# A change to a kernel

A Trainium2 kernel in raw Bass. Each change is traced through the code before it is run; then its result is given, and at the end why.

## The inputs

From the reference program:

~~~python
kernel_name = 'mk_gps_d2_gnn_r16_9a1049'
~~~

The reference program's inputs, by name, type and shape:

~~~text
x: float32 [3125, 256]
src: int32 [100000]
dst: int32 [100000]
edge_attr_128: float32 [100000, 128]
edge_type_8: int32 [100000]
node_type_4: int32 [3125]
L0_gnn_Wn: float32 [256, 256]
L0_gnn_bn: float32 [256]
L0_gnn_We: float32 [256, 128]
L0_gnn_be: float32 [256]
L0_gnn_attn: float32 [1, 1, 256]
L0_mix_w_qkv: float32 [768, 256, 5]
L0_mix_bn_gamma: float32 [768]
L0_mix_bn_beta: float32 [768]
L0_mix_w_dw: float32 [768, 1, 5]
L0_mix_w_pw: float32 [768, 32, 1]
L0_mix_w_res: float32 [256, 512, 1]
L0_mix_b_res: float32 [256]
L0_ffn_gate_w: float32 [256, 16]
L0_ffn_gate_b: float32 [16]
L0_ffn_w1: float32 [16, 256, 512]
L0_ffn_b1: float32 [16, 512]
L0_ffn_w2: float32 [16, 512, 256]
L0_ffn_b2: float32 [16, 256]
L0_ffn_gamma: float32 [256]
L0_ffn_beta: float32 [256]
L1_gnn_k_linears: float32 [4, 256, 256]
L1_gnn_q_linears: float32 [4, 256, 256]
L1_gnn_v_linears: float32 [4, 256, 256]
L1_gnn_a_linears: float32 [4, 256, 256]
L1_gnn_relation_att: float32 [8, 4, 64, 64]
L1_gnn_relation_msg: float32 [8, 4, 64, 64]
L1_gnn_relation_pri: float32 [8, 4]
L1_gnn_skip: float32 [4]
L1_mix_w_norm1: float32 [256]
L1_mix_w_qkv: float32 [256, 768]
L1_mix_w_out: float32 [256, 256]
L1_mix_b_out: float32 [256]
L1_mix_w_norm2: float32 [256]
L1_ffn_Wg: float32 [256, 8]
L1_ffn_bg: float32 [8]
L1_ffn_W1: float32 [8, 256, 512]
L1_ffn_b1: float32 [8, 512]
L1_ffn_W2: float32 [8, 512, 256]
L1_ffn_b2: float32 [8, 256]
~~~

## The kernel

This version passes the check below. Parts that the changes do not touch are left out, as marked.

~~~python
from contextlib import ExitStack
import math
import numpy as np
import concourse.bass as bass
from concourse import mybir
F32 = mybir.dt.float32
I32 = mybir.dt.int32
U32 = mybir.dt.uint32
BF16 = mybir.dt.bfloat16
I16 = mybir.dt.int16
ALU = mybir.AluOpType
ACT = mybir.ActivationFunctionType
X_AX = mybir.AxisListType.X
N = 3125
P = 125
NT = 25
D = 256
# ... lines 18 to 21 left out
NTI = EP // 512
NS = NTI + NT - 1
BS = 4
KVR = 11
CB = 4 * BS
NB = NS // BS
CH_DF, CH_DB, CH_CA, CH_CB, CH_OH, CHW = 0, 4 * CB + 4, 8 * CB + 8, 9 * CB + 8, 10 * CB + 8, 10 * CB + 8 + 2 * P
# ... lines 29 to 31 left out
RW = 260
HW = 258
KVF = 11
BIG = 1.0e30
PADN = 4000
MX = float(np.float32(0.99999))
T0 = float(0.5 * math.log((1.0 + MX) / (1.0 - MX)))
# ... lines 39 to 43 left out
        self.engine, self.done, self.n, self.seen = engine, done, 0, {}
    def wait_ge(self, *marks):
        for m in marks:
            if isinstance(m, list):
                self.wait_ge(*m)
            elif m is not None and self.seen.get(id(m[0]), 0) < m[1]:
                self.seen[id(m[0])] = m[1]
                self.engine.wait_ge(*m)
    def then_inc(self, inst):
        self.n += 1
        inst.then_inc(self.done, 1)
        return (self.done, self.n)
# ... lines 56 to 61 left out
    def then_inc(self, inst):
        self.n += 16
        inst.then_inc(self.landed, 16)
        return (self.landed, self.n)
# ... lines 66 to 68 left out
def build(nc, I, out):
    ctx = ExitStack()
    with ctx:
        def sem(name):
            return ctx.enter_context(nc.semaphore(name))
        vec, act, ten, gps, syn = nc.vector, nc.scalar, nc.tensor, nc.gpsimd, nc.sync
        V, A, T, G, S = (Engine(e, sem(s)) for e, s in ((vec, "vector_done"), (act, "scalar_done"), (ten, "tensor_done"),
                                                        (gps, "gpsimd_done"), (syn, "sync_done")))
        dmas = []
        def dma(name):
            dmas.append(Dma(sem(name)))
            return dmas[-1]
# ... lines 81 to 84 left out
        at = {}
# ... lines 86 to 122 left out
        bank = [ctx.enter_context(nc.psum_tensor(f"bank{i}", [128, 512], F32)) for i in range(8)]
# ... lines 124 to 126 left out
            def get(self, *dims, parts=128, dt=None):
                n = int(np.prod(dims))
                v = mem[0:parts, self.at:self.at + n]
                self.at += n
                assert self.at <= WIDE, self.at
                if dt is not None:
                    v = v.bitcast(dt)
                if len(dims) == 2:
                    v = v.rearrange("p (a b) -> p a b", b=dims[1])
                if len(dims) == 3:
                    v = v.rearrange("p (a b c) -> p a b c", b=dims[1], c=dims[2])
                return v
# ... lines 139 to 144 left out
        chain_d = dram("chain_d", [NB, CHW])
# ... lines 146 to 158 left out
        def rowb(ap, off, n, parts=128):
# ... lines 160 to 167 left out
        ident = top.get(128)
# ... lines 169 to 172 left out
        ones = top.get(128)
# ... lines 174 to 184 left out
        X = top.get(NT, D, parts=P)
# ... lines 186 to 208 left out
        def scalar_ln_end(t, dst, src):
            return A.then_inc(act.activation(dst[:, t, :], src[:, t, :], ACT.Identity, bias=mv[:, t, 0:1],
                                             scale=rstd[:, t:t + 1]))
        s2 = Arena(BASE)
        HQAT = s2.at
        HQ = s2.get(2, N)
# ... lines 215 to 228 left out
        def tables():
# ... lines 230 to 242 left out
            last = s1.get(NTI, parts=NT - 1)
# ... lines 244 to 323 left out
            def tensor_():
# ... lines 325 to 329 left out
                for kc in range(2):
                    tm = ten.matmul(bank[6][:, 1:2], attnCB[:, kc, :], WeB[:, kc, 128:129], start=kc == 0, stop=kc == 1)
# ... lines 332 to 346 left out
                for t in range(NT):
# ... lines 348 to 350 left out
                    for k in range(2):
                        tm = ten.matmul(bank[3 + t % 3][0:P, 0:D], XTb[t % 3][:, k, :], WnT[:, k, :], start=k == 0, stop=k == 1)
                    at["table", t] = T.then_inc(tm)
                    if 8 <= t < 16:
                        yield from turn_steps(t - 8)
            def vector_():
                at["ones", 0] = V.then_inc(vec.memset(ones, 1.0))
                V.wait_ge((yield "steps in", 0))
                V.then_inc(vec.tensor_copy(last, lastI))
                V.then_inc(vec.tensor_scalar(bound, pid[0:NT - 1, :], float(P), float(P), ALU.mult, ALU.add))
                V.wait_ge(V.now)
                V.then_inc(vec.tensor_scalar(last, last, bound[:, 0:1], None, ALU.is_lt))
                V.wait_ge(V.now)
                V.then_inc(vec.tensor_reduce(first, last, X_AX, ALU.add))
# ... lines 365 to 374 left out
                V.wait_ge((yield "ident", 0), V.now)
# ... lines 376 to 379 left out
                for k in range(2):
                    n = min(128, NS - 128 * k)
                    for w, of in ((0, TI), (1, JV)):
                        V.then_inc(vec.tensor_tensor_reduce(junk[:, 0:n], of[:, 128 * k:128 * k + n], ident[:, 0:n], 1.0, 0.0,
# ... lines 384 to 390 left out
                V.wait_ge((yield "weights", 0))
# ... lines 392 to 409 left out
                def norm(t):
# ... lines 411 to 441 left out
                def chain_rows():
# ... lines 443 to 458 left out
                    V.then_inc(vec.tensor_scalar(ch[:, CH_OH:CH_OH + P], iota[0:NB, 0:P], kf[:, 0:1], None, ALU.is_equal))
                    at["chain", 0] = V.then_inc(vec.tensor_scalar(ch[:, CH_OH + P:CH_OH + 2 * P], iota[0:NB, 0:P], kf[:, 0:1], None,
                                                                  ALU.not_equal))
                yield from norm(0)
                yield from norm(1)
                for t in range(NT):
                    if t + 2 < NT:
                        yield from norm(t + 2)
                    hp = HPb[t % 4]
                    V.wait_ge((yield "table", t), (yield "row stored", t - 4))
                    at["added", t] = V.then_inc(vec.tensor_tensor(hp[:, 0:D], bank[3 + t % 3][0:P, 0:D], bnB[0:P, :], ALU.add))
                    V.wait_ge(V.now)
                    at["row", t] = V.then_inc(vec.tensor_tensor_reduce(junk2, hp[:, 0:D], attnB[0:P, :], 1.0, 0.0, ALU.mult,
# ... lines 472 to 483 left out
        def tensor_slots(hot, NE):
            ten.matmul(bank[3][0:P, 0:NT * NE], tri[0:P, 0:P], hot, start=True, stop=True)
            return T.then_inc(ten.matmul(bank[4][0:P, 0:NT * NE], ones[0:P, 0:P], hot, start=True, stop=True))
# ... lines 487 to 490 left out
        def vector_slots(b, NE, nsl, groupI, summed):
# ... lines 492 to 508 left out
            V.then_inc(vec.tensor_tensor_scan(t0, ones[0:P, 0:NE], cnt_, 0.0, ALU.mult, ALU.add))
# ... lines 510 to 514 left out
            V.then_inc(vec.tensor_reduce(es, cmp_, X_AX, ALU.add))
            V.wait_ge(V.now)
            V.then_inc(vec.tensor_copy(groupI, es))
            V.then_inc(vec.tensor_tensor(slot, cum, tot, ALU.subtract))
            V.wait_ge(V.now)
            V.then_inc(vec.tensor_tensor(slot, slot, pre, ALU.add))
# ... lines 521 to 527 stand in the diff
            LAG = 8
            own = Arena(OWN)
            ring = [own.get(4, HW) for _ in range(KVF)]
            ea = [own.get(4, 128) for _ in range(3)]
            Mb = [own.get(4, P) for _ in range(2)]
# ... lines 533 to 542 stand in the diff
            eT = own.get(128)
            ex = [own.get(BS, 4) for _ in range(2)]
            cols = own.get(2)
            Rv = [own.get(1, parts=P) for _ in range(2)]
            sums, links = bank[0], bank[1]
            used = lambda v: v.rearrange("p (s x) -> p s x", s=BS)[:, :, 0:4]
            steps = lambda v: v.rearrange("p (s i) -> p s i", s=BS)
            def sync_graph():
                def features(g):
                    S.wait_ge((yield "logits", g - 3))
                    t = syn.value_load(REG[0:1, 1, g:g + 1], min_val=0, max_val=NTI - 1)
                    at["ea", g] = load_eat[g % 3].then_inc(
                        syn.dma_start(ea[g % 3].rearrange("p i e -> p (i e)"), I["eat"][bass.ds(t, 1), :, :].rearrange("a p e -> (a p) e")))
                def masks(n):
                    S.wait_ge((yield "shifted", n - 1), (yield "masks zero", 0))
                    for s in range(BS):
                        at["mask", n] = load_first_mask.then_inc(syn.dma_start(
                            mask[32 * s:32 * s + 4, :, :].rearrange("r a f -> r (a f)"),
# ... lines 561 to 567 stand in the diff
                    if g + 2 < NS:
                        yield from features(g + 2)
                    if g % BS == 2:
                        yield from masks(g // BS)
# ... lines 572 to 581 left out
            def tensor_graph():
                def logits(g):
# ... lines 584 to 591 left out
                    if s == 3:
                        T.wait_ge((yield "ratio out", n - 1))
                    for i in range(4):
                        ten.matmul(links[32 * s:32 * s + 32, 0:128], Wpad[:, 31 - i:63 - i], ea[g % 3][:, i, :], start=i == 0, stop=False)
                    at["logits", g] = T.then_inc(
                        ten.matmul(links[32 * s:32 * s + 4, 0:128], ring[g % KVF][:, :, D + 1], ident, start=False, stop=True))
                def turn_ends(n):
                    T.wait_ge((yield "scanned", n), (yield "ratio out", n - 1))
                    ten.transpose(links[0:1, 128:256], mx[:, 0:1], ident)
# ... lines 601 to 614 stand in the diff
                        tm = ten.matmul(sums[0:P, 0:D + 1], Mb[g % 2][:, k, :], ring[g % KVF][:, k, 0:D + 1], start=k == 0, stop=k == 3)
                    at["summed", g] = at["weighted sums", g] = T.then_inc(tm)
                for g in range(NS + LAG + 1):
                    n, s = g // BS - 1, g % BS
# ... lines 619 to 623 left out
                    if chained and s == 2:
                        yield from columns(n)
# ... lines 626 to 631 left out
            def scalar_graph():
                for g in range(NS + LAG):
                    n, s = g // BS - 1, g % BS
                    if s == 3 and 0 <= n < NB:
                        A.wait_ge((yield "shifted", n), (yield "gap", n))
                        act.activation(r1, r1, ACT.Exp)
                        at["exp", n] = A.then_inc(act.activation(eT, fw, ACT.Exp))
                    if s == 0 and 0 <= n - 1 < NB:
                        A.wait_ge((yield "weights", n - 1), (yield "weighted", BS * (n - 3) + BS - 1), (yield "added", BS * (n - 3)))
                        act.activation(ex[(n - 1) % 2], used(links[:, 128:256]), ACT.Copy)
                        at["ex", n - 1] = at["ratio out", n - 1] = A.then_inc(act.activation(Rv[(n - 1) % 2], links[0:P, 386:387], ACT.Copy))
                    k = g - LAG
                    if 0 <= k < NS:
                        A.wait_ge((yield "ex", k // BS), (yield "logits", k))
                        for i in range(4):
                            w = act.activation(ring[k % KVF][:, i, 0:D + 1], ring[k % KVF][:, i, 0:D + 1], ACT.Identity,
                                               scale=ex[k // BS % 2][:, k % BS, i:i + 1])
                        at["weighted", k] = A.then_inc(w)
                    yield
                    if s == 0 and 0 <= n < NB:
                        A.wait_ge((yield "logits", BS * n + BS - 1), (yield "shifted", n - 1))
                        at["logit rows", n] = A.then_inc(act.activation(zl, links[:, 0:128], ACT.Identity, bias=beC))
                    yield
            def vector_graph():
# ... lines 656 to 662 left out
                def carry(n):
                    V.then_inc(vec.tensor_copy(lf[:, 0:1], sf[:, CB:CB + 1]))
                    V.wait_ge((yield "ends", n), (yield "chain", n))
                    vec.tensor_copy(steps(lf[:, 1:CB + 1]), used(links[0:1, 256:384]))
                    V.then_inc(vec.tensor_copy(steps(lb[:, 0:CB]), used(links[0:1, 128:256])))
                    V.wait_ge(V.now)
                    vec.tensor_tensor_scan(sf, chain[:, CH_DF:CH_DF + CB + 1], lf, 0.0, ALU.add, ALU.max)
                    V.then_inc(vec.tensor_tensor_scan(sb[:, ::-1], chain[:, CH_DB:CH_DB + CB + 1][:, ::-1], lb[:, ::-1], 0.0, ALU.add, ALU.max))
                    V.wait_ge(V.now)
                    vec.tensor_tensor(used(cfr), steps(sf[:, 0:CB]), steps(chain[:, CH_CA:CH_CA + CB]), ALU.add)
                    at["carries", n] = V.then_inc(vec.tensor_tensor(used(cbr), steps(sb[:, 1:CB + 1]), steps(chain[:, CH_CB:CH_CB + CB]), ALU.add))
                    V.then_inc(vec.scalar_tensor_tensor(t1, sb[:, 0:1], chain[:, CH_CA:CH_CA + 1], lf[:, 0:1], ALU.add, ALU.max))
                    V.wait_ge(V.now, (yield "ratio row", n - 1))
                    at["gap", n] = V.then_inc(vec.tensor_tensor(r1, lf[:, 0:1], t1, ALU.subtract))
                def shift(n):
                    V.wait_ge((yield "columns", n))
                    V.then_inc(vec.tensor_copy(cols, links[:, 384:386]))
# ... lines 680 to 688 left out
                def add(g):
                    V.wait_ge((yield "summed", g), (yield "added", g - 1), (yield "ex", g // BS))
                    j = vec.value_load(REG[0:1, 0, g:g + 1], min_val=0, max_val=NT - 1)
                    a = acc[0:P, bass.ds(j, 1), 0:D + 1].rearrange("p a d -> p (a d)")
                    if g % BS == 0:
                        at["added", g] = V.then_inc(vec.scalar_tensor_tensor(a, a, Rv[g // BS % 2], sums[0:P, 0:D + 1], ALU.mult, ALU.add))
                    else:
# ... lines 696 to 704 stand in the diff
                        yield from one_hot(g - LAG)
                    yield
                    if 0 <= g - LAG - 2 < NS:
                        yield from add(g - LAG - 2)
                    yield
                    if s < 3 and 0 <= n < NB:
                        yield from (scan, carry, shift)[s](n)
                    yield
# ... lines 713 to 721 stand in the diff
            bsc = own.get(6)
            bbi = own.get(6)
            wres = own.get(4, D)
# ... lines 725 to 735 left out
            def vector_prepare():
# ... lines 737 to 750 left out
                V.then_inc(vec.tensor_reduce(slF, sm_.rearrange("p e t -> p t e"), X_AX, ALU.add))
# ... lines 752 to 763 left out
                V.then_inc(vec.tensor_scalar(spare, ones[:, 0:NTS], pid, float(NTS), ALU.mult, ALU.mult))
# ... lines 765 to 768 left out
            def scalar_mixer():
# ... lines 770 to 772 left out
                A.wait_ge((yield "pointwise zero", 0))
                for g in range(4):
                    at["mixer weights", 0] = load_m.then_inc(
                        act.dma_start(Wd[32 * g:32 * g + 32, :, 32 * g:32 * g + 32], I["w_pw"][g]))
                A.wait_ge((yield "mean over deviation", 0))
                for t in range(NT):
                    A.then_inc(act.activation(junk, X[:, t, :], ACT.Square, bias=nmr[:, t:t + 1],
                                              scale=rstd[:, t:t + 1], accum_out=ss[:, t:t + 1]))
                    A.wait_ge(A.now)
                at["row norm", 0] = A.then_inc(act.activation(ss, ss, ACT.Sqrt))
                A.wait_ge((yield "ratio", 0))
                at["log", 0] = A.then_inc(act.activation(r, r, ACT.Ln))
                yield
                def ball(t):
                    A.wait_ge((yield "log factor", 0), (yield "h0 turned", t - 3))
                    at["h0", t] = A.then_inc(act.activation(H0b[t % 3], X[:, t, :], ACT.Identity, bias=nmr[:, t:t + 1],
                                                            scale=fac[:, t:t + 1]))
# ... lines 790 to 794 left out
                for oc in range(6):
# ... lines 796 to 798 left out
                    at["deviation", oc] = A.then_inc(act.activation(bsc[:, oc:oc + 1], bsc[:, oc:oc + 1], ACT.Sqrt))
# ... lines 800 to 803 left out
                at["final norm", 0] = A.then_inc(act.activation(ss3, ss3, ACT.Sqrt))
                for m in range(NT):
                    A.wait_ge((yield "res", m), A.now)
                    A.then_inc(act.activation(junk, FX[:, m, :], ACT.Square, accum_out=ss4[:, m:m + 1]))
                yield
                A.wait_ge(A.now)
                at["out norm", 0] = A.then_inc(act.activation(ss4, ss4, ACT.Sqrt))
                A.wait_ge((yield "out norm floor", 0))
                at["tanh", 0] = A.then_inc(act.activation(f4, n4, ACT.Tanh))
                yield
            def tensor_mixer():
                yield
                for t in range(NT):
                    T.wait_ge((yield "h0", t), (yield "h0 out", t - 3))
                    for k in range(2):
                        tp = ten.transpose(bank[2 + t % 3][:, k * P:(k + 1) * P], H0b[t % 3][:, 128 * k:128 * k + 128], ident[0:P, 0:P])
# ... lines 820 to 825 left out
                for oc in range(6):
                    for b, (l0, n) in enumerate(BLK):
                        T.wait_ge((yield "conv out", k - 6))
                        for q in range(2):
                            tm = ten.matmul(bank[2 + k % 6][:, 0:n], Wc[:, q, 128 * oc:128 * oc + 128], HQ[:, q, l0:l0 + n],
                                            start=q == 0, stop=q == 1)
                        at["conv", k] = T.then_inc(tm)
                        k += 1
                        yield
                T.wait_ge((yield "conv out", 41))
# ... lines 836 to 839 left out
            def vector_mixer():
                at["pointwise zero", 0] = V.then_inc(vec.memset(Wd, 0.0))
                V.then_inc(vec.scalar_tensor_tensor(nmr, mv[:, :, 0], -1.0, rstd, ALU.mult, ALU.mult))
                at["mean over deviation", 0] = V.now
                V.wait_ge((yield "row norm", 0))
# ... lines 845 to 852 left out
                at["ratio", 0] = V.then_inc(vec.scalar_tensor_tensor(r, y, 1.0, r, ALU.add, ALU.mult))
# ... lines 854 to 887 left out
                for oc in range(6):
                    V.wait_ge(V.now)
                    for b, (l0, n) in enumerate(BLK):
                        V.wait_ge((yield "conv", k))
                        at["conv out", k] = V.then_inc(vec.bn_stats(bst[:, b, :], bank[2 + k % 6][:, 0:n]))
                        k += 1
                        yield
                    c1, c2 = bsc[:, oc:oc + 1], bbi[:, oc:oc + 1]
# ... lines 896 to 906 left out
                    at["batch norm", oc] = V.then_inc(vec.tensor_tensor(c2, bnb[:, oc:oc + 1], c2, ALU.subtract))
                V.wait_ge((yield "mixer weights", 0))
                for oc in range(6):
                    at["pointwise", 0] = V.then_inc(vec.tensor_scalar(Wd[:, oc, :], Wd[:, oc, :], wdwC[:, oc:oc + 1], None, ALU.mult))
                yield
                yield from alternate(vector_blocks(0), vector_blocks(1), 13)
                V.wait_ge((yield "final norm", 0))
# ... lines 914 to 917 left out
                V.then_inc(vec.scalar_tensor_tensor(f3, ss3, T0, f3, ALU.min, ALU.mult))
# ... lines 919 to 923 left out
                V.wait_ge((yield "out norm", 0))
                at["out norm floor", 0] = V.then_inc(vec.tensor_scalar(n4, ss4, 1e-15, None, ALU.max))
# ... lines 926 to 931 left out
                    V.then_inc(vec.scalar_tensor_tensor(X[:, m, :], FX[:, m, :], f4[:, m:m + 1], XL[:, m, :], ALU.mult, ALU.add))
                yield
            WHICH = ((0, 2, 4, 6, 8, 10, 12), (1, 3, 5, 7, 9, 11))
# ... lines 935 to 969 stand in the diff
                    for q in range(4):
                        A.wait_ge((yield "attended", z, 4 * m + q))
# ... lines 972 to 977 stand in the diff
                    yield
# ... lines 979 to 995 stand in the diff
                        for q in range(2):
# ... lines 997 to 1036 stand in the diff
                    yield
            def vector_blocks(z):
                SB, RD, nb, psn = SBs[z], RDs[z], nbs[z], bank[NORM[z]]
                V.wait_ge((yield "conv", 41))
                m = f = 0
                def factor(n, norm):
                    V.wait_ge(norm)
                    V.then_inc(vec.tensor_scalar(nb[0][:, 0:n], nb[0][:, 0:n], 1e-15, None, ALU.max))
                    V.wait_ge(V.now)
                    V.then_inc(vec.reciprocal(nb[1][:, 0:n], nb[0][:, 0:n]))
# ... lines 1047 to 1062 stand in the diff
                        at["pointwise out", z, 6 * m + oc] = V.then_inc(
# ... lines 1064 to 1073 stand in the diff
                        V.wait_ge(V.now)
                        V.then_inc(vec.tensor_scalar(r_, v, 1e-15, None, ALU.add))
                        yield
                        V.wait_ge(V.now)
# ... lines 1078 to 1088 left out
                        at["block out", z, m] = V.then_inc(vec.tensor_tensor(v, v, q, ALU.mult))
                        yield
                    V.wait_ge(V.now)
                    vs = attended(tb, SB, n)
                    for q in range(4):
                        V.wait_ge((yield "heads", z, 4 * m + q))
# ... lines 1095 to 1100 stand in the diff
                        V.then_inc(vec.tensor_copy(FX[:, tile, :], bank[FINAL[z]][0:P, 0:D]))
                        at["final out", z, f] = V.then_inc(
                            vec.tensor_copy(ss3[:, tile:tile + 1], bank[FINAL[z]][0:P, D:D + 1]))
                        f += 1
# ... lines 1105 to 1115 left out
        load_gate, load_b2, store_y = (dma(s) for s in ("load_gate", "load_b2", "store_y"))
        load_weight = [dma(f"load_weight{i}") for i in range(4)]
        gathered_y = [dma(f"gathered_y{i}") for i in range(4)]
        store_slot = [dma(f"store_slot{i}") for i in range(8)]
        load_pair = [dma(f"load_pair{i}") for i in range(4)]
        def experts(low, mid, high, NE, y, base, wall, b2, gw, gb, func, weighted, before, finish):
# ... lines 1122 to 1136 left out
            row = [high.get(5, 128, parts=P) for _ in range(2)]
# ... lines 1138 to 1157 left out
            def scalar_():
                load_gate.then_inc(act.dma_start(gwc, gw.rearrange("(k p) n -> p k n", p=128)))
                at["gate weights", 0] = load_gate.then_inc(act.dma_start(gbB, rowb(gb, 0, NE)))
                yield from before("scalar")
                A.wait_ge((yield "sums read", 0 if before is not no_sums else -1))
# ... lines 1163 to 1170 left out
                for s in range(nsl):
                    A.wait_ge((yield "first", s), (yield "second", s - 2))
                    h, b = hTb[s % 2], bank[2 + s % 3]
                    for c in range(4):
                        at["hidden", s] = A.then_inc(act.activation(h[:, c, :], b[:, 128 * c:128 * c + 128], func,
                                                                    bias=wbuf[s % 4][:, 2048 + c:2049 + c]))
                    yield
                yield from finish("scalar")
            def tensor_():
                def turn_y(t):
                    T.wait_ge((yield "y", t if before is not no_sums else -1), (yield "yT", t - 2))
                    for k in range(2):
                        tp = ten.transpose(bank[t % 2][:, k * P:(k + 1) * P], y[:, t, 128 * k:128 * k + 128], ident[0:P, 0:P])
                    at["y turned", t] = T.then_inc(tp)
                yield from turn_y(0)
                for t in range(NT):
                    if t + 1 < NT:
                        yield from turn_y(t + 1)
                    T.wait_ge((yield "yT", t), (yield "gate weights", 0))
                    for k in range(2):
                        tm = ten.matmul(bank[2 + t // 5][0:P, NE * (t % 5):NE * (t % 5) + NE], yTb[t % 3][:, k, :], gwc[:, k, :],
                                        start=k == 0, stop=k == 1)
                    at["logits", t] = T.then_inc(tm)
                T.wait_ge((yield "chosen", 4))
                at["group sums", 0] = tensor_slots(cm.rearrange("p t e -> p e t"), NE)
                for c in range(10):
                    T.wait_ge((yield "row places", c), (yield "tile places", c))
                    for i in range(5):
                        tm = ten.matmul(bank[5][:, 0:nsl], row[c % 2][:, i, :], tile[c % 2][:, i, :], start=c + i == 0, stop=c == 9 and i == 4)
                    at["numbers", c] = T.then_inc(tm)
                def turn(s):
                    T.wait_ge((yield "slot rows", s), (yield "xT", s - 2))
                    for k in range(2):
                        tp = ten.transpose(bank[s % 2][:, 128 * k:128 * k + 128], xb[s % 4][:, 128 * k:128 * k + 128], ident)
                    at["turned", s] = T.then_inc(tp)
                def second(s):
                    T.wait_ge((yield "hidden", s), (yield "slot out", s - 3), (yield "number out", 0))
                    for c in range(4):
                        tm = ten.matmul(bank[5 + s % 3][:, 0:D], hTb[s % 2][:, c, :], wbuf[s % 4][:, 1024 + D * c:1024 + D * c + D],
                                        start=c == 0, stop=c == 3)
                    at["second", s] = T.then_inc(tm)
                yield from turn(0)
                for s in range(nsl):
                    if s + 1 < nsl:
                        yield from turn(s + 1)
                    T.wait_ge((yield "xT", s), (yield "slot weights", s), (yield "hidden", s - 3), (yield "slot groups", 0))
                    w, b = wbuf[s % 4], bank[2 + s % 3]
                    for c in range(4):
                        for q in range(2):
                            tm = ten.matmul(b[:, 128 * c:128 * c + 128], w[:, 512 * q + 128 * c:512 * q + 128 * c + 128],
                                            xTb[s % 2][:, q, :], start=q == 0, stop=q == 1)
                    at["first", s] = T.then_inc(tm)
# ... lines 1223 to 1226 left out
            def vector_():
                yield from before("vector")
                V.then_inc(vec.tensor_scalar(spare, ones[:, 0:nsl], pid, float(nsl), ALU.mult, ALU.mult))
# ... lines 1230 to 1258 left out
                V.then_inc(vec.tensor_reduce(sl[:, 0, :], oh1, X_AX, ALU.add))
                V.then_inc(vec.tensor_reduce(sl[:, 1, :], oh2, X_AX, ALU.add))
# ... lines 1261 to 1269 left out
                for c in range(10):
                    k, a = c // 5, 5 * (c % 5)
                    V.wait_ge((yield "numbers", c - 2))
                    at["tile ones", c] = V.then_inc(vec.tensor_tensor(tile[c % 2], bc(iota[0:P, 0:nsl], 1, 5), bc(hf[:, k, a:a + 5], 2, nsl),
# ... lines 1274 to 1439 left out
        def first_finish(who, k=None):
# ... lines 1441 to 1481 left out
            def scale(k):
# ... lines 1483 to 1510 left out
        def relations():
# ... lines 1512 to 1527 left out
            def tensor_():
# ... lines 1529 to 1533 left out
                def typed(s):
                    T.wait_ge((yield "xT", s), (yield "kv", s - 1), (yield "q rest", s - 1))
                    tau = ten.value_load(tauI[0:1, s:s + 1], min_val=0, max_val=3)
                    for m, ps, done in ((0, bank[1][:, 0:D], None), (2, bank[1][:, D:2 * D], "kv raw"), (1, bank[2][:, 0:D], "q raw")):
                        for k in range(2):
                            tm = ten.matmul(ps, XTb[s % 2][:, k, :], LWv[m][:, k, bass.ds(tau, 1), :].rearrange("p a n -> p (a n)"),
# ... lines 1540 to 1666 left out
            r1 = s6.get(NT, parts=P)
# ... lines 1668 to 1724 left out
            def tensor_mixer():
# ... lines 1726 to 1732 left out
                def keys(t):
                    T.wait_ge((yield "x1T", t), (yield "k", t - 1), (yield "v", t - 1))
                    for k in range(2):
                        tm = ten.matmul(bank[6][0:P, :], x1T[t % 2][:, k, :], wq[:, k, 256:768], start=k == 0, stop=k == 1)
                    at["mixer kv raw", t] = at["x1T free", t] = T.then_inc(tm)
                def kv_sum(t):
                    T.wait_ge((yield "k", t), (yield "v", t))
                    for c in range(2):
                        tm = ten.matmul(bank[7][:, 129 * c:129 * c + 129], kph[t % 2][:, 128 * c:128 * c + 128], vv[t % 2][:, c, :],
                                        start=t == 0 and c == 0, stop=t == NT - 1 and c == 1)
                    at["kv sum", t] = T.then_inc(tm)
                def queries(t):
                    T.wait_ge((yield "x1T", NT + t), (yield "out added", t - 2), (yield "q", t - 1))
                    for c in range(2):
                        for k in range(2):
                            tm = ten.matmul(bank[6][:, c * P:(c + 1) * P], wq[:, k, 128 * c:128 * c + 128], x1T[(NT + t) % 2][:, k, :],
# ... lines 1749 to 1769 left out
                for i in range(NT + 1):
# ... lines 1771 to 1776 left out
                    if i < NT:
                        T.wait_ge((yield "q", i), (yield "kv matrix", 0), (yield "o", i - 1))
                        for c in range(2):
                            tm = ten.matmul(bank[7][0:P, 132 * c:132 * c + 132], qph[i % 2][:, c, :], KVm[:, c, :], start=True, stop=True)
# ... lines 1781 to 1793 left out
            def vector_mixer():
# ... lines 1795 to 1806 left out
                def norm(u):
# ... lines 1808 to 1899 left out
        def second_graph():
            LAG = 8
            R = 4 * CB
# ... lines 1903 to 1917 left out
            chain = [own.get(CHW, parts=R) for _ in range(2)]
            lf, lb, sf, sb = (own.get(2, CB + 1, parts=R) for _ in range(4))
# ... lines 1920 to 1957 left out
            def tensor_():
                def expand(g):
# ... lines 1960 to 1962 left out
                    for k in range(4):
                        b = bank[(2 * g + k // 2) % 4]
                        for x_ in range(3):
                            tm = ten.matmul(b[:, D * (k % 2):D * (k % 2) + D], MTb[g % 3][:, 128 * k:128 * k + 128], q[x_],
                                            start=x_ == 0, stop=x_ == 2)
                    at["expanded", g] = T.then_inc(tm)
                def add(g):
                    w = vw[g % 3].rearrange("p i h d -> p i (h d)")
                    T.wait_ge((yield "weighted", g), (yield "one-hot", g), (yield "added", g - 2))
                    for k in range(4):
                        tm = ten.matmul(bank[4 + g % 2][0:P, 0:RW], Mb[g % 3][:, k, :], w[:, k, :], start=k == 0, stop=k == 3)
# ... lines 1974 to 1996 left out
            def scalar_():
# ... lines 1998 to 2000 left out
                def weight(k, rows):
                    kv, w, e = kvb[k % KVR], vw[k % 3], ex[k // BS % 2]
                    for i in rows:
                        for h in range(4):
                            c = 16 * h + 4 * (k % BS) + i
                            last = act.activation(w[:, i, h, 0:64], kv[:, i, D + 64 * h:D + 64 * h + 64], ACT.Identity, scale=e[:, c:c + 1])
# ... lines 2007 to 2120 left out
        def typed_sums():
            ar = Arena(after_acc)
            den = ar.get(NT, 4, parts=P)
            AL = ar.get(2, 1024)
# ... lines 2125 to 2287 left out
~~~

## The check

Each version is built for the chip and then run in the instruction-level simulator with its race detector on. The run must end, and the outputs must be finite and agree with the reference within bounds. A version can fail by a data race, a semaphore race, a deadlock, NaN or inf, wrong values, a read of memory that it has not written, or a refusal by the build. The simulator fills memory that was never written with NaN and refuses most reads of bytes that still belong to an earlier tile. The race detector takes semaphore waits and drains, with what follows from them, as order. Queue order serves between TensorE's matmuls and transposes, except in the row-tile case below; on another engine it does not order a compute instruction's write after an earlier compute instruction's read, whatever the distance. It also counts as data races, when nothing orders them, two engines on one PSUM bank and 32-partition quadrant, reads included; two matmuls from different row tiles of one tiling mode into one bank and quadrant; and two Pool instructions in which different Q7 cores both read or both write the same 16 partitions, the cores being counted from each operand's start partition. A wait on an engine's compute instruction covers its earlier compute instructions. Most reads of SBUF or PSUM bytes last written under another tensor's name are refused, padding included.

## Change 1, to the kernel above

~~~diff
--- before.py
+++ after.py
@@ -521,7 +521,7 @@
             V.wait_ge(V.now)
             return V.then_inc(vec.scalar_tensor_tensor(slot, bc(t0, 2, NT), 128.0, slot, ALU.mult, ALU.add))
         load_eat = [dma(f"load_eat{i}") for i in range(3)]
-        load_first_mask, load_first_chain, copy_mask = (dma(s) for s in ("load_first_mask", "load_first_chain", "copy_mask"))
+        load_first_mask, load_first_chain, load_first_hots = (dma(s) for s in ("load_first_mask", "load_first_chain", "load_first_hots"))
         gathered_row = [dma(f"gathered_row{i}") for i in range(KVF)]
         Y = mem[0:P, BASE:BASE + NT * D].rearrange("p (t d) -> p t d", d=D)
         def first_graph():
@@ -533,10 +533,13 @@
             acc_at = own.at
             acc = own.get(NT, HW)
             mask = own.get(4, 128)
-            chain = own.get(CHW, parts=1)
+            chain = own.get(CH_OH, parts=1)
             lf, lb, sf, sb = (own.get(CB + 1, parts=1) for _ in range(4))
-            cfr, cbr = own.get(128, parts=1), own.get(128, parts=1)
-            t1, r1 = own.get(1, parts=1), own.get(1, parts=1)
+            carried = own.get(128, parts=33)
+            hots = own.get(P, parts=33)
+            ratio = own.get(1, parts=33)
+            cfr, cbr, r1 = carried[0:1, :], carried[32:33, :], ratio[0:1, :]
+            t1 = own.get(1, parts=1)
             zl = own.get(128)
             fw = own.get(128)
             mx = own.get(128)
@@ -561,7 +564,11 @@
                             mask_d[BS * n + s:BS * n + s + 1, :].rearrange("g (i f) -> (g i) f", i=4)))
                 def chains(n):
                     S.wait_ge((yield "ratio row", n - 1))
-                    at["chain", n] = load_first_chain.then_inc(syn.dma_start(chain, chain_d[n:n + 1, :]))
+                    at["chain", n] = load_first_chain.then_inc(syn.dma_start(chain, chain_d[n:n + 1, 0:CH_OH]))
+                    S.wait_ge((yield "chain ones", 0))
+                    for k in range(2):
+                        at["hots", n] = load_first_hots.then_inc(
+                            syn.dma_start(hots[32 * k:32 * k + 1, :], chain_d[n:n + 1, CH_OH + P * k:CH_OH + P * k + P]))
                 yield from features(0)
                 yield from features(1)
                 for g in range(NS):
@@ -601,14 +608,12 @@
                     at["ends", n] = T.then_inc(ten.transpose(links[0:1, 256:384], mx[:, 127:128], ident))
                 def columns(n):
                     T.wait_ge((yield "carries", n))
-                    ten.matmul(links[:, 384:385], cfr, ones[0:1, 0:1], start=True, stop=True)
-                    at["columns", n] = T.then_inc(ten.matmul(links[:, 385:386], cbr, ones[0:1, 0:1], start=True, stop=True))
+                    at["columns", n] = T.then_inc(ten.matmul(links[:, 384:386], carried, ident[0:33, 0:33:32], start=True, stop=True))
                 def turn_back(n):
                     T.wait_ge((yield "exp", n))
                     ten.transpose(links[:, 128:256], eT, ident)
-                    ten.matmul(links[0:P, 386:387], chain[:, CH_OH:CH_OH + P], r1, start=True, stop=False)
-                    at["ratio row", n] = at["weights", n] = T.then_inc(
-                        ten.matmul(links[0:P, 386:387], chain[:, CH_OH + P:CH_OH + 2 * P], ones[0:1, 0:1], start=False, stop=True))
+                    T.wait_ge((yield "hots", n))
+                    at["ratio row", n] = at["weights", n] = T.then_inc(ten.matmul(links[0:P, 386:387], hots, ratio, start=True, stop=True))
                 def add(g):
                     T.wait_ge((yield "weighted", g), (yield "one-hot", g), (yield "added", g - 1))
                     for k in range(4):
@@ -696,9 +701,10 @@
                         at["added", g] = V.then_inc(vec.tensor_tensor(a, a, sums[0:P, 0:D + 1], ALU.add))
                 V.then_inc(vec.memset(acc, 0.0))
                 at["masks zero", 0] = V.then_inc(vec.memset(mask, 0.0))
-                for v in (sf, lb, cfr, cbr):
+                for v in (sf, lb, carried, hots, ratio):
                     V.then_inc(vec.memset(v, 0.0))
                 V.wait_ge(V.now)
+                at["chain ones", 0] = V.then_inc(vec.memset(ratio[32:33, :], 1.0))
                 for g in range(NS + LAG + 2):
                     n, s = g // BS - 1, g % BS
                     if 0 <= g - LAG < NS:
@@ -713,9 +719,8 @@
             TB = [own.get(6, 250) for _ in range(2)]
             SLOTS = own.at
             SBs = [own.get(6, 250) for _ in range(2)]
-            RDs = [own.get(4, 250) for _ in range(2)]
-            sqb = [[own.get(250), RDs[z][:, 0, :]] for z in range(2)]
-            nbs = [[own.get(250) for _ in range(2)] for _ in range(2)]
+            RDs = [own.get(6, 250) for _ in range(2)]
+            nbs = [[own.get(250) for _ in range(3)] for _ in range(2)]
             Wd = own.get(6, 128)
             bst = own.get(7, 6)
             bmv = own.get(6, 2)
@@ -935,35 +940,34 @@
             PAIR = ((2, 3), (5, 6))
             NORM = FINAL = (4, 7)
             def scalar_blocks(z):
-                SB, RD, nb, sq, psn = SBs[z], RDs[z], nbs[z], sqb[z], bank[NORM[z]]
+                SB, RD, nb, psn = SBs[z], RDs[z], nbs[z], bank[NORM[z]]
                 A.wait_ge((yield "batch norm", 5))
-                c = m = f = 0
+                m = f = 0
                 for b in WHICH[z]:
                     l0, n = HALF[b]
                     tb = TB[z][:, :, 0:n]
-                    def square(src, *before):
-                        nonlocal c
-                        A.wait_ge((yield "norm sum", z, c - 2), *before)
-                        at["square", z, c] = A.then_inc(act.activation(sq[c % 2][:, 0:n], src, ACT.Square))
-                        c += 1
                     A.wait_ge((yield "final", z, f - 1))
                     f += n // P
+                    for oc in range(7):
+                        if oc < 6:
+                            A.wait_ge((yield "block conv", z, 6 * m + oc))
+                            at["block relu", z, 6 * m + oc] = A.then_inc(act.activation(
+                                tb[:, oc, :], bank[PAIR[z][oc % 2]][:, 0:n], ACT.Relu, bias=bbi[:, oc:oc + 1], scale=bsc[:, oc:oc + 1]))
+                        if oc:
+                            A.wait_ge(at["block relu", z, 6 * m + oc - 1])
+                            at["square", z, 12 * m + oc - 1] = A.then_inc(act.activation(SB[:, oc - 1, 0:n], tb[:, oc - 1, :], ACT.Square))
+                        yield
+                    yield
+                    A.wait_ge((yield "norm sum", z, 2 * m), (yield "block out", z, m - 1))
+                    at["block norm", z, 2 * m] = A.then_inc(act.activation(nb[0][:, 0:n], psn[:, 0:n], ACT.Sqrt))
+                    yield
                     for oc in range(6):
-                        A.wait_ge((yield "block conv", z, 6 * m + oc))
-                        at["block relu", z, 6 * m + oc] = A.then_inc(act.activation(
-                            tb[:, oc, :], bank[PAIR[z][oc % 2]][:, 0:n], ACT.Relu, bias=bbi[:, oc:oc + 1], scale=bsc[:, oc:oc + 1]))
-                        yield from square(tb[:, oc, :], A.now)
-                        yield
-                    A.wait_ge((yield "norm sum", z, c - 1), (yield "block out", z, m - 1))
-                    at["block norm", z, 2 * m] = A.then_inc(act.activation(nb[0][:, 0:n], psn[:, 0:n], ACT.Sqrt))
-                    yield
-                    A.wait_ge((yield "scaled", z, m))
-                    for oc in range(6):
-                        yield from square(tb[:, oc, :])
                         A.wait_ge((yield "pointwise out", z, 6 * m + oc))
-                        yield from square(bank[PAIR[z][oc % 2]][:, 0:n])
-                        yield
-                    A.wait_ge((yield "norm sum", z, c - 1))
+                        at["square", z, 12 * m + 6 + oc] = A.then_inc(
+                            act.activation(RD[:, oc, 0:n], bank[PAIR[z][oc % 2]][:, 0:n], ACT.Square))
+                        yield
+                    yield
+                    A.wait_ge((yield "norm sum", z, 2 * m + 1))
                     at["block norm", z, 2 * m + 1] = A.then_inc(act.activation(nb[0][:, 0:n], psn[:, 0:n], ACT.Sqrt))
                     for _ in range(14):
                         yield
@@ -972,6 +976,7 @@
                         at["attended square", z, 4 * m + q] = A.then_inc(
                             act.activation(RD[:, q, 0:n], attended(tb, SB, n)[q], ACT.Square))
                         yield
+                    yield
                     for _ in range(0, n, P):
                         yield
                     m += 1
@@ -979,17 +984,12 @@
             def attended(tb, SB, n):
                 return [tb[:, 4, :], tb[:, 5, :], SB[:, 4, 0:n], SB[:, 5, 0:n]]
             def tensor_blocks(z):
-                SB, RD, sq, psn = SBs[z], RDs[z], sqb[z], bank[NORM[z]]
+                SB, RD, nb, psn = SBs[z], RDs[z], nbs[z], bank[NORM[z]]
                 T.wait_ge((yield "pointwise", 0))
-                c = m = f = 0
+                m = f = 0
                 for b in WHICH[z]:
                     l0, n = HALF[b]
                     tb = TB[z][:, :, 0:n]
-                    def norm_sum(k, last):
-                        nonlocal c
-                        T.wait_ge((yield "square", z, c))
-                        at["norm sum", z, c] = T.then_inc(ten.matmul(psn[:, 0:n], ones, sq[c % 2][:, 0:n], start=k == 0, stop=k == last))
-                        c += 1
                     T.wait_ge((yield "attended", z, 4 * m - 1), (yield "final out", z, f - 1))
                     for oc in range(6):
                         T.wait_ge((yield "block relu", z, 6 * m + oc - 2 if oc >= 2 else -1))
@@ -997,40 +997,41 @@
                             tm = ten.matmul(bank[PAIR[z][oc % 2]][:, 0:n], Wc[:, q, 128 * oc:128 * oc + 128], HQ[:, q, l0:l0 + n],
                                             start=q == 0, stop=q == 1)
                         at["block conv", z, 6 * m + oc] = T.then_inc(tm)
-                        if oc:
-                            yield from norm_sum(oc - 1, 5)
-                        yield
-                    yield from norm_sum(5, 5)
-                    yield
-                    T.wait_ge((yield "block norm", z, 2 * m), (yield "scaled", z, m))
+                        yield
+                    yield
+                    T.wait_ge((yield "squares", z, 2 * m))
+                    at["norm sum", z, 2 * m] = T.then_inc(ten.matmul(psn[:, 0:n], ones, nb[1][:, 0:n], start=True, stop=True))
+                    yield
+                    T.wait_ge((yield "scaled", z, m))
                     for oc in range(6):
                         ps = bank[PAIR[z][oc % 2]]
-                        T.wait_ge((yield "square", z, c - 3 if oc >= 2 else -1), (yield "attended", z, 4 * m - 2 + oc if oc < 2 else -1))
+                        T.wait_ge((yield "square", z, 12 * m + 6 + oc - 2 if oc >= 2 else -1),
+                                  (yield "pointwise out", z, 6 * m + oc - 2 if oc >= 2 else -1))
                         at["pointwise sum", z, 6 * m + oc] = T.then_inc(
                             ten.matmul(ps[:, 0:n], Wd[:, oc, :], tb[:, oc, :], start=True, stop=True))
-                        yield from norm_sum(2 * oc, 11)
-                        yield from norm_sum(2 * oc + 1, 11)
-                        yield
+                        yield
+                    yield
+                    T.wait_ge((yield "squares", z, 2 * m + 1))
+                    ten.matmul(psn[:, 0:n], ident, nb[2][:, 0:n], start=True, stop=False)
+                    at["norm sum", z, 2 * m + 1] = T.then_inc(ten.matmul(psn[:, 0:n], ones, nb[1][:, 0:n], start=False, stop=True))
+                    yield
                     for _ in range(14):
                         yield
                     for q in range(4):
                         kk = tb[:, 2 + q, :] if q < 2 else SB[:, q, 0:n]
-                        T.wait_ge((yield "block out", z, m), (yield "square", z, c - 3 + 2 * q if q < 2 else -1),
-                                  (yield "attended", z, 4 * m + q - 2 if q >= 2 else -1))
+                        T.wait_ge((yield "block out", z, m), (yield "attended", z, 4 * m + q - 2 if q >= 2 else -1))
                         at["heads", z, 4 * m + q] = T.then_inc(
                             ten.matmul(bank[PAIR[z][q % 2]][:, 0:n], blk, kk, start=True, stop=True))
                         yield
                     vs = attended(tb, SB, n)
                     ps = bank[FINAL[z]]
-                    T.wait_ge((yield "attended square", z, 4 * m + 3), (yield "attended", z, 4 * m + 3),
-                              (yield "block norm", z, 2 * m + 1))
+                    yield
+                    T.wait_ge((yield "attended squares", z, m), (yield "attended", z, 4 * m + 3), (yield "block norm", z, 2 * m + 1))
                     for m0 in range(0, n, P):
                         T.wait_ge((yield "final out", z, f - 1))
                         for q in range(4):
                             ten.matmul(ps[0:P, 0:D], vs[q][:, m0:m0 + P], wres[:, q, :], start=q == 0, stop=q == 3)
-                        for q in range(4):
-                            tm = ten.matmul(ps[0:P, D:D + 1], RD[:, q, m0:m0 + P], ones[:, 0:1], start=q == 0, stop=q == 3)
-                        at["final", z, f] = T.then_inc(tm)
+                        at["final", z, f] = T.then_inc(ten.matmul(ps[0:P, D:D + 1], nb[1][:, m0:m0 + P], ones[:, 0:1], start=True, stop=True))
                         f += 1
                         yield
                     m += 1
@@ -1047,16 +1048,23 @@
                     V.wait_ge(V.now)
                     V.then_inc(vec.scalar_tensor_tensor(nb[1][:, 0:n], nb[0][:, 0:n], T0, nb[1][:, 0:n], ALU.min, ALU.mult))
                     V.wait_ge(V.now)
+                def over_channels(v, n):
+                    return V.then_inc(vec.tensor_reduce(nb[1][:, 0:n], v.rearrange("p c n -> p n c"), X_AX, ALU.add))
                 for b in WHICH[z]:
                     l0, n = HALF[b]
                     tb = TB[z][:, :, 0:n]
-                    for _ in range(6):
-                        yield
+                    for _ in range(7):
+                        yield
+                    V.wait_ge((yield "square", z, 12 * m + 5), (yield "final", z, f - 1))
+                    at["squares", z, 2 * m] = over_channels(SB[:, :, 0:n], n)
+                    yield
+                    V.wait_ge((yield "norm sum", z, 2 * m))
                     factor(n, (yield "block norm", z, 2 * m))
-                    yield
-                    V.wait_ge((yield "square", z, 18 * m + 5))
                     at["scaled", z, m] = V.then_inc(vec.tensor_tensor(tb, tb, bc(nb[1][:, 0:n], 1, 6), ALU.mult))
-                    V.wait_ge((yield "final", z, f - 1))
+                    V.then_inc(vec.tensor_scalar(nb[2][:, 0:n], nb[0][:, 0:n], T0, None, ALU.min))
+                    V.wait_ge(V.now)
+                    V.then_inc(vec.tensor_tensor(nb[2][:, 0:n], nb[2][:, 0:n], nb[2][:, 0:n], ALU.mult))
+                    yield
                     for oc in range(6):
                         ps = bank[PAIR[z][oc % 2]]
                         V.wait_ge((yield "pointwise sum", z, 6 * m + oc))
@@ -1064,10 +1072,14 @@
                             vec.tensor_scalar(SB[:, oc, 0:n], ps[:, 0:n], 0.0, None, ALU.max) if oc < 4 else
                             vec.tensor_copy(SB[:, oc, 0:n], ps[:, 0:n]))
                         yield
+                    V.wait_ge((yield "square", z, 12 * m + 11), V.now)
+                    at["squares", z, 2 * m + 1] = over_channels(RD[:, :, 0:n], n)
+                    yield
+                    V.wait_ge((yield "norm sum", z, 2 * m + 1))
                     factor(n, (yield "block norm", z, 2 * m + 1))
                     f2, g2 = nb[1][:, 0:n], nb[0][:, 0:n]
                     V.then_inc(vec.tensor_tensor(g2, f2, f2, ALU.mult))
-                    V.wait_ge(V.now, (yield "square", z, 18 * m + 17))
+                    V.wait_ge(V.now)
                     for v, r_, q in ((tb[:, 4:6, :], RD[:, 0:2, 0:n], tb[:, 0:2, :]), (SB[:, 4:6, 0:n], RD[:, 2:4, 0:n], SB[:, 0:2, 0:n])):
                         V.then_inc(vec.tensor_tensor(v, v, bc(f2, 1, 2), ALU.mult))
                         yield
@@ -1095,6 +1107,9 @@
                         at["attended", z, 4 * m + q] = V.then_inc(
                             vec.tensor_tensor(vs[q], vs[q], bank[PAIR[z][q % 2]][:, 0:n], ALU.mult))
                         yield
+                    V.wait_ge((yield "attended square", z, 4 * m + 3))
+                    at["attended squares", z, m] = over_channels(RD[:, 0:4, 0:n], n)
+                    yield
                     for m0 in range(0, n, P):
                         tile = (l0 + m0) // P
                         V.wait_ge((yield "final", z, f))
~~~

### Trace

1. Hunks in order.
 - Line 521: DMA semaphore `copy_mask` becomes `load_first_hots`.
 - Line 533: `chain` shrinks from CHW = 418 to CH_OH = 168 words. `cfr`, `cbr` become rows 0 and 32 of `carried`; `r1` becomes row 0 of `ratio`; `hots` is a new [33, 125] buffer.
 - Line 561: `chains(n)` loads 168 words, then two rows into `hots`.
 - Line 601: two K=1 pairs of matmuls become two K=33 matmuls into bank 1, columns 384:386 and 386.
 - Line 696: memsets of `carried`, `hots`, `ratio`, then 1.0 into `ratio[32:33]`.
 - Line 713: `RDs` 4 to 6 rows, `sqb` gone, `nbs` 2 to 3.
 - Lines 935 to 1107: squares go to `SB` and `RD`, VectorE sums them over channels into `nb[1]`, one or two matmuls sum over partitions in bank 4 or 7; slots are re-counted.

2. Does `copy_mask` have a user? None is printed; `masks` uses `load_first_mask`. Any use elsewhere is left out.

3. Graph arena: chain saves 250 words, `carried` saves 128, `hots` costs 125, `ratio` replaces `r1`. The total shrinks.

4. Values of `columns`: `ident[0:33, 0:33:32]` picks columns 0 and 32, shape [33, 2]. Output column 0 is sum over k of carried[k, m]·ident[k, 0] = row 0 = `cfr`; column 1 is row 32 = `cbr`. Rows 1 to 31 hold zeros from the memset, so no NaN enters. `shift` still reads 384:386 in that order. Values agree.

5. Values of the ratio: hots row 0 times r1, plus hots row 32 times 1.0, is the old two-matmul sum. The K=33 operands start at partition 0, as do the K=128 ones, so no second row tile of one mode appears. `cbr` is written at partition 32 from two inputs at partition 0: both inputs share a quadrant, so the VectorE hang condition is not met.

6. Who writes `hots` first? The memset, then `V.wait_ge(V.now)`, then "chain ones" is marked; S waits for "chain ones" before the two DMAs. The mark is set before VectorE's first yield in its loop, so S cannot be stuck on it. T waits for "hots" n, value 32(n+1) after both DMAs: n = 0 gives 32, n = 1 gives 64. The next increments are issued only after "ratio row" n-1, the matmul following T's wait. That also orders the overwrite of `hots` after its read. Completion order of the two DMAs does not matter because the full count is awaited.

7. `chain` is overwritten after "ratio row" n-1. Its readers are VectorE's `carry` instructions up to `t1`; "gap" n-1 follows a wait on `t1`, A's exp waits for "gap", T's ratio matmul waits for "exp". Ordered. `r1` is rewritten after "ratio row" n-1, and `carried` after "columns" n-1 through `shift`.

8. Mixer space: `RDs` +1000 words, `sqb` -500, `nbs` +500, net +1000 words (4000 bytes per partition). WIDE and OWN are left out, so the total cannot be formed.

9. Slots per block, counting bare yields. Scalar 7+1+1+6+1+14+4+1 = 35 plus n/P plus the closing 1. Tensor 6+1+1+6+1+1+14+4+1 = 35 plus n/P plus the closing 1. Vector 7+1+1+6+1, then the attention part matching 14, then 4+1 = 35 plus n/P plus the closing 1. Could a cycle arise?
 - Slot 6: A's square 5. Slot 7: V's reduce waits for it, T's norm sum waits for V. Slot 8: A's Sqrt waits for T slot 7, V's factor waits for A, T's pointwise 0 waits for "scaled".
 - Slot 9: V waits for T slot 8, A waits for V. Slot 10: T (oc = 2) waits for A and V of slot 9.
 - Slot 14: A's last square. Slot 15: V reduces, T sums. Slot 16: A's Sqrt, then V.
 - Slots 30 to 33 heads, attended, square; slot 34 V's reduce; slot 35 T's final.
 Every wait points to an earlier slot or onward within one slot, and the two z halves use different banks. No cycle.

10. `SB` as square scratch: block m's first write follows A's wait on "final" f-1. T's final had waited for "attended squares", which waited for A's attended square 3, so T's, V's and A's old reads of `SB[4]`, `SB[5]` are done. First block: f-1 = -1 and, in the printed lines, there is no earlier user. Each square waits for its own relu through `A.wait_ge(at["block relu", ...])`. VectorE overwrites `SB` in slot 9 after the reduce, with `V.wait_ge(V.now)` in `factor` between.

11. `RD`: A writes row oc after "pointwise out" 6m+oc, a VectorE instruction later than block m-1's "attended squares", so the old reads are done. V rewrites rows 0 to 3 after `V.wait_ge((yield "square", z, 12 * m + 11), V.now)` and the waits in `factor`. Attended squares of A wait for "attended", after all V use.

12. `nb[1]`: block m's reduce waits for "final" f-1, which orders T's last read of it. Before each `factor` there is a wait on the norm sum, so T's read precedes the reciprocal's write. The second reduce follows `V.now`, so `scaled` has read it. The third follows "block out" and a `V.now` wait.

13. `nb[0]` is rewritten by the second Sqrt after norm sum 2m+1, which waits for "squares" 2m+1; that covers the earlier V reads, the `T0` min included. `nb[2]` is squared after `V.wait_ge(V.now)`, read by T after its wait for "squares" 2m+1, and rewritten next block after V has waited for norm sum 2m+1.

14. Removed waits. Pointwise oc < 2 lost "attended" and "square": conv already waited for "attended" 4m-1, and "scaled" follows square 5, hence relu 4 and 5. Heads q < 2 lost "square": "block out" follows V's wait on square 12m+11, so A's PSUM reads are over. On PAIR banks V reads first, A waits for it, T oc+2 waits for both. No bank conflict. In bank 4 or 7, the second sum follows block norm 2m through V's `factor`, and the final follows block norm 2m+1.

15. Arithmetic. Old second norm: sum of scaled tb squares plus pointwise squares. Scaled tb has norm min(norm, T0), replicated on every partition by `ones`; `ident` adds its square once per partition, `ones` adds the `RD` sum. Equal up to rounding. The accumulation pair is adjacent in one bank, start then stop. The final norm column sums 4 rows by V, then 128 partitions by T: same quantity. For the last n = 125, all slices use 0:n.

16. Forecast: no fault traced. The riskiest new access is T's final read of `nb[1]` against the next block's reduce, closed by `V.wait_ge((yield "square", z, 12 * m + 5), (yield "final", z, f - 1))`. What remains open is the unseen arena total. A pass is expected.

Verdict before the run: it passes the check (chance of passing: 83 in 100).

### Result

The version passed the check.

## Why change 1 passed

A near version failed with a data race:

~~~text
PsumBankConflict: PSUM bank conflict (core 0): DVE READ(bank2) and the earlier Activation READ(bank2) both use PSUM bank 2, partitions 0-31, and nothing orders them: the earlier instruction is Activation instruction #246 and engine DVE is only synchronized with Activation instructions through #245.
Prior Instruction I-3715 : ACT Activation wait:S[tensor_done]>=209 out=[dt.float32@mem_set+46118:[[52800, 128], [1, 250]]] in=[dt.float32@bank2_set:[[512, 128], [1, 250]], 0, 1, 0] func=ActivationFunctionType.Square  update:S[scalar_done]++1
[cut]
~~~

From that version to this one:

~~~diff
--- before.py
+++ after.py
@@ -963,5 +963,5 @@
                     yield
                     for oc in range(6):
-                        A.wait_ge((yield "pointwise sum", z, 6 * m + oc))
+                        A.wait_ge((yield "pointwise out", z, 6 * m + oc))
                         at["square", z, 12 * m + 6 + oc] = A.then_inc(
                             act.activation(RD[:, oc, 0:n], bank[PAIR[z][oc % 2]][:, 0:n], ACT.Square))
~~~

The easiest place to break is the pointwise stage, where ScalarE and VectorE both read the same PSUM bank. VectorE reads `ps[:, 0:n]` into `SB`, and ScalarE squares `bank[PAIR[z][oc % 2]][:, 0:n]` into `RD`. The near version let ScalarE wait on "pointwise sum", the same TensorE mark VectorE waits on, so nothing ordered the two readers. Its message shows an Activation `Square` on bank 2 with `wait:S[tensor_done]>=209`, and a DVE READ of bank 2 synchronized only through Activation #245, one short of #246. The DVE instruction is not printed; likely it is the "pointwise out" read.

The passing line is `A.wait_ge((yield "pointwise out", z, 6 * m + oc))`: ScalarE starts after VectorE has read. The next use of the bank is closed too. TensorE's pointwise `oc` waits for the square and for "pointwise out" of `oc - 2`, and VectorE waits for that matmul. Before the heads, `V.wait_ge((yield "square", z, 12 * m + 11), V.now)` covers the last squares.

The deciding rule, two engines on one bank and quadrant with reads included, comes from the message and the check. The Trainium skill's page "PSUM — Partial Sum Buffer" agrees: ScalarE read against VectorE read raised the collision on every measured execute. This kernel on a chip: not run.

The trace in hindsight. Step 14 decided it: "V reads first, A waits for it, T oc+2 waits for both" is the order that the near version lacks. Step 16 named a different access, TensorE's last read of `nb[1]`, as the riskiest; its closing line holds too.

No step's conclusion proved false. Step 14 misstates one removed wait: for `oc < 2` the old line `c - 3 if oc >= 2 else -1` named no "square", so pointwise lost "attended" there and, before the loop, "block norm" 2m, which "scaled" still covers through `factor`.

Step 9 rested on left-out lines: VectorE's 14 slots between its second `factor` and the attended products are not all printed, so its count of 35 was partly assumed. Step 10's "no earlier user" of `SB` also rests on unseen arena lines. The pass settles the open arena total of step 8, whether `copy_mask` is still used, and the feared slot cycle.

To carry over. When a change lets ScalarE and VectorE both read one matmul result in PSUM, check that one reader waits on the other and not merely on the matmul, and that the next write to that bank waits for both.
